# A change to a kernel

A Trainium2 kernel in raw Bass. Each change is traced through the code before it is run; then its result is given, and at the end why.

## The inputs

From the reference program:

~~~python
kernel_name = 'mk_metaformer_d2_conv_nchw1024_r4_6d2b71'
~~~

The reference program's inputs, by name, type and shape:

~~~text
x: float32 [16, 256, 16, 16]
L0_conv_conv_w: float32 [8, 8]
L0_conv_conv_b: float32 [8]
L0_conv_gn_w: float32 [8]
L0_conv_gn_b: float32 [8]
L0_ffn_gate_w: float32 [8, 256]
L0_ffn_w1: float32 [8, 512, 256]
L0_ffn_w2: float32 [8, 256, 512]
L0_ffn_w3: float32 [8, 512, 256]
L1_conv_weight: float32 [256, 256]
L1_conv_bias: float32 [256, 1]
L1_ffn_gate_w: float32 [256, 8]
L1_ffn_gate_b: float32 [8]
L1_ffn_w1: float32 [8, 256, 1024]
L1_ffn_b1: float32 [8, 1024]
L1_ffn_w2: float32 [8, 1024, 256]
L1_ffn_b2: float32 [8, 256]
~~~

## The kernel

This version passes the check below. Parts that the changes do not touch are left out, as marked.

~~~python
from contextlib import ExitStack
import concourse.bass as bass
from concourse import mybir
ALU = mybir.AluOpType
ACT = mybir.ActivationFunctionType
AX = mybir.AxisListType
F32 = mybir.dt.float32
F16 = mybir.dt.float16
I32 = mybir.dt.int32
U32 = mybir.dt.uint32
P = 128
NB, C, HW = 16, 256, 16
L = HW * HW
KC = C // P
HB = NB // 2
UT = L // P
NT = NB * UT
CG = 8
NG = P // CG
E = 8
FH = (512, 1024)
TILE = 256
TILES = (2 * NB * L + E * TILE) // TILE
GROUPS = TILES * TILE // P
XSCALE = 1024.0
BIG = 2.0 ** 14
def bass_metaformer(nc, x, conv_w, conv_b, gn_w, gn_b, gate0, w1, w2, w3, weight, bias,
                    gate1, gate1_b, v1, b1, v2, b2, out):
    ctx = ExitStack()
    with ctx:
        def sb(name, shape, dt=F32):
            return ctx.enter_context(nc.sbuf_tensor(name, shape, dt))
        def sem(name):
# ... lines 34 to 42 stand in the diff
        yb = bank[6]
        misc = bank[7]
        tok = sb("tok", [P, NT, C])
        region = sb("region", [P, 8192])
        wreg = sb("wreg", [P, 32768])
# ... lines 48 to 60 stand in the diff
        w1_s = wreg[:, 0:8192].bitcast(F16).rearrange("p (e k s n) -> p e k s n", e=E, k=KC, s=2)
        w3_s = wreg[:, 8192:16384].bitcast(F16).rearrange("p (e k s n) -> p e k s n", e=E, k=KC, s=2)
        w2_s = wreg[:, 16384:24576].bitcast(F16).rearrange("p (e c s n) -> p e c s n", e=E, c=4, s=2)
        stage0 = wreg[:, 24576:30720].rearrange("p (j m n) -> p j m n", j=2, m=3)
        PIECES = 32
# ... lines 66 to 80 left out
        xn = sb("xn", [P, 2, UT, C])
        xt = sb("xt", [P, 2, KC, L])
        ident = sb("ident", [P, P])
# ... lines 84 to 89 left out
        st = st_lg[:, 0:NT * 6].rearrange("p (t s) -> p t s", s=6)
        tmp = st_lg[:, NT * 6:].rearrange("p (q t) -> p q t", q=4)
        logits = st_lg[:, 0:NT * E].rearrange("p (t e) -> p t e", e=E)
        st_gn = xt[:, 0].rearrange("p k n -> p (k n)")[:, 0:384].rearrange("p (n s) -> p n s", s=6)
        x_cols = xt[:].rearrange("p j k n -> p (j k n)").bitcast(F16).rearrange(
            "p (j r s k n) -> p j r s k n", j=2, r=2, s=2, k=KC)
# ... lines 96 to 104 stand in the diff
        xn_all, xt_all = (v.rearrange("p j a c -> p (j a c)") for v in (xn[:], xt[:]))
        hot_lane = xn_all[:, 0:8 * P // 2].bitcast(F16).rearrange("p (b n) -> p b n", n=P)
        by_choice = lambda v: v.rearrange("p (k t) -> p k t", k=2)
        slot_i, lane_i, group_i = (by_choice(xn_all[:, 512 + 64 * q:576 + 64 * q].bitcast(U32)) for q in range(3))
# ... lines 109 to 111 left out
        hot_one = xt_all[:, 8 * GROUPS:12 * GROUPS].bitcast(F16).rearrange("p (b n) -> p b n", n=GROUPS)
        pad_f, sum_f, to_f = (xn_all[:, 704 + GROUPS * q:704 + GROUPS * (q + 1)] for q in range(3))
        conv1_wt = sb("conv1_wt", [P, KC, C])
        gate_w = sb("gate_w", [P, 2, KC, E])
# ... lines 116 to 121 stand in the diff
        bounds = sb("bounds", [P, E + 1], I32)
        routed = sb("routed", [P, C])
        moves = routed[:, 0:2 * GROUPS + 12].bitcast(U32).rearrange("p (g m) -> p g m", m=2)
        before16 = routed[:, 2 * GROUPS + 12:2 * GROUPS + 12 + P // 2].bitcast(F16)
# ... lines 126 to 129 left out
        lane = sb("lane", [P, 3])
# ... lines 131 to 135 left out
        fac = [sb("fac", [P, 3, E]), next(own1).rearrange("p (m e) -> p m e", m=3)]
# ... lines 137 to 140 left out
        step = sem("vector_step")
        consts = sem("consts")
        params = sem("params")
        x_loaded = [sem(f"x_loaded_{q}") for q in range(4)]
        x_turned, x_copied = sem2("x_turned"), sem2("x_copied")
        stats = sem("stats")
        var_ready, sd_ready = sem("var_ready"), sem("sd_ready")
        norm_order = {0: 1, 4: 2, 1: 3, 2: 4, 3: 5}
        xn_ready, xn_turned, xt_ready, xt_used = sem2("xn_ready"), sem2("xn_turned"), sem2("xt_ready"), sem2("xt_used")
        bd_ready, lines_ready, gates_psum, sig_ready = sem("bd_ready"), sem("lines_ready"), sem("gates_psum"), sem("sig_ready")
        signed, pool_mid, gated_by_pool = sem("signed"), sem("pool_mid"), sem("gated_by_pool")
        gated_mid, gn_stats = sem("gated_mid"), sem("gn_stats")
        logit_ready, logit_turned, logit_sub, logit_exp = sem("logit_ready"), sem("logit_turned"), sem("logit_sub"), sem("logit_exp")
# ... lines 154 to 160 stand in the diff
                body(i)
        def image_rows(v):
            return v.rearrange("p (b h w) -> p b h w", b=NB, h=HW)
# ... lines 164 to 170 left out
        def free(eng, semaphore, count):
            if not isinstance(count, int) or count > 0:
                eng.wait_ge(semaphore, count)
        scratch = wreg[:, 32256:32768]
        nat_loaded, nat_turned, nat_copied, bias_loaded = sem("nat_loaded"), sem("nat_turned"), sem("nat_copied"), sem("bias_loaded")
        small_psum, small_ready = sem("small_psum"), sem("small_ready")
        gates_loaded = sem("gates_loaded")
        two = lambda name: [sem(f"{name}{f}") for f in range(2)]
        rows_hi, rows_ready = sem2("rows_hi"), sem2("rows_ready")
        logits_kept, exp_in, exp_out = sem2("logits_kept"), two("exp_in"), two("exp_out")
        hots_ready, counts_psum, moves_ready, rows_stored = two("hots_ready"), two("counts_psum"), two("moves_ready"), two("rows_stored")
# ... lines 182 to 190 stand in the diff
        sum_loaded, summed, peak1_ready = [sem(f"sum_loaded{j}") for j in range(3)], sem("summed"), sem("peak1_ready")
        v_loaded, pieces_passed = sem2("v_loaded"), sem("pieces_passed")
        stage_loaded = sem2("stage_loaded")
        w_scale, w_turned, w_hi, w_lo = two("w_scale"), sem("w_turned"), sem("w_hi"), sem("w_lo")
        before_again = sem("before_again")
        fac_ready = two("fac_ready")
        xr_loaded, xc_ready = ([two(f"{name}{r}_") for r in range(2)] for name in ("xr_loaded", "xc_ready"))
        z_ready, silu_done, hid_ready, hi_ready, lo_ready = two("z_ready"), two("silu_done"), sem("hid_ready"), two("hi_ready"), two("lo_ready")
        y_ready, y_copied, y_free = two("y_ready"), two("y_copied"), two("y_free")
        bias_added, conv_added = sem2("bias_added"), sem2("conv_added")
# ... lines 201 to 207 left out
        def _(sp):
            for q in range(4):
                sp.dma_start(x_in[:, 4 * q:4 * q + 4].rearrange("p b k n -> p (b k) n"),
                             x[4 * q:4 * q + 4].rearrange("b (k p) l -> p (b k) l", p=P)).then_inc(x_loaded[q], 16)
            sp.dma_start(conv1_nat, weight.rearrange("(q p) i -> p q i", p=P)).then_inc(nat_loaded, 16)
            sp.dma_start(gate0_nat, gate0).then_inc(nat_loaded, 16)
            sp.dma_start(b1_nat, b1.rearrange("e (c n) -> (e c) n", n=P)).then_inc(nat_loaded, 16)
            sp.dma_start(small8[:, 0:CG], conv_w.rearrange("o i -> i o"), allow_slow_non_contiguous=True).then_inc(params, 16)
            for c, v in enumerate((conv_b, gn_w, gn_b)):
                sp.dma_start(small8[:, CG + c:CG + c + 1], v.rearrange("(c a) -> c a", a=1)).then_inc(params, 16)
            sp.dma_start(gate_w[:, 1], gate1.rearrange("(k p) e -> p k e", p=P)).then_inc(gates_loaded, 16)
            def load_stage0(e, j, loaded):
                for m, w in enumerate((w1, w3)):
                    sp.dma_start(stage0[:, j, m].rearrange("p (c d) -> p c d", c=4),
                                 w[bass.ds(e, 1)].rearrange("a (c p) d -> p (a c) d", p=P)).then_inc(loaded[j], 16)
                sp.dma_start(stage0[:, j, 2].rearrange("p (c h) -> p c h", c=KC),
                             w2[bass.ds(e, 1)].rearrange("a (c p) h -> p (a c) h", p=P)).then_inc(loaded[j], 16)
# ... lines 225 to 239 stand in the diff
                free(sp, summed, n - 2)
                load_half(sp, sum_in[:, n % 3], n % 2, n // 2).then_inc(sum_loaded[n % 3], 16)
            with sp.Fori(0, HB // 2 - 1) as h:
                for j in range(2):
                    store_rows(0, 2 * h + j)
                    sp.wait_ge(peak_ready, 2 * h + j + 1)
# ... lines 246 to 251 stand in the diff
                for j in range(2):
                    sp.wait_ge(w_turned, 6 * (2 * i + j - 1))
                    load_stage0(2 * i + j, j, stage_loaded)
            def turn_rows(f, n):
                for r in range(2):
# ... lines 257 to 263 stand in the diff
                                 split_v[e, :, q * 2 * FH[1]:(q + 1) * 2 * FH[1]]).then_inc(v_loaded[e % 2], 16)
            def turn_tiles(f):
                sp.wait_ge(moves_ready[f], 1)
# ... lines 267 to 269 left out
                for e in range(E):
                    with sp.Fori(edges[e], edges[e + 1]) as n:
                        sp.wait_ge(z_ready[f], 4 * n + 4)
                        turn_rows(f, n + 2)
                    if f == 1 and e < E - 2:
                        with sp.Fori(edges[e + 1], edges[e + 1] + 1) as m:
                            sp.wait_ge(y_ready[1], m)
# ... lines 277 to 302 stand in the diff
            ones, wide_i = scratch[:, 0:P], scratch[:, 2 * P:3 * P].bitcast(I32)
            nc.gpsimd.memset(ones, 1.0).then_inc(consts, 1)
            nc.gpsimd.memset(ident[:], 0.0).then_inc(consts, 1)
# ... lines 306 to 310 left out
            nc.gpsimd.iota(int_e[:, 1, 1:3], [[P, 2]], base=(2 * NT + 1) * P, channel_multiplier=1).then_inc(consts, 1)
            pool.wait_ge(consts, 8)
            nc.gpsimd.tensor_copy(count16[:], wide_i).then_inc(consts, 1)
            nc.gpsimd.tensor_copy(lane[:], int_e[:, 1, 0:3]).then_inc(consts, 1)
# ... lines 315 to 328 left out
            nc.gpsimd.tensor_copy(ident16[:], ident[:]).then_inc(consts, 1)
# ... lines 330 to 334 left out
            for n, (r, k) in enumerate(((0, 0), (0, 1), (1, 1))):
# ... lines 336 to 339 left out
                gate_by_rows(nc.gpsimd, r, k).then_inc(pool_mid, 1)
# ... lines 341 to 347 stand in the diff
                with pool.Fori(n, n + 1) as m:
                    waits(m)
# ... lines 350 to 352 left out
            def feed_experts(f):
                if f == 0:
                    pool.wait_ge(peak1_ready, 1)
                    nc.gpsimd.memset(piece_out[:, 2].rearrange("p m s n -> p (m s n)"), 0.0)
                    spread_peaks(1)
# ... lines 358 to 364 stand in the diff
                to, bias_of = ((gate_b[:], gate1_b), (b2_all, b2))[f]
                pool.dma_start(to, bias_of.partition_broadcast(P)).then_inc(y_free[f], 16)
                def put(n, copied):
                    pool.wait_ge(y_free[f], 32 * n + 16)
                    nc.gpsimd.tensor_copy(put_now[:], moves[:, bass.ds(2 * n, 2), 1]).then_inc(puts_copied[f], 1)
                    after(n, lambda m: pool.wait_ge(puts_copied[f], m + 1))
# ... lines 371 to 377 stand in the diff
                    nc.gpsimd.tensor_copy(fetch_now[:], moves[:, bass.ds(2 * n, 2), 0]).then_inc(fetches_copied[f], 1)
                    after(n, lambda m: pool.wait_ge(fetches_copied[f], m + 1))
# ... lines 380 to 387 stand in the diff
                with pool.Fori(0, total // 2) as p:
# ... lines 389 to 393 left out
                def all_done(m):
                    for r in range(2):
                        pool.wait_ge(xr_loaded[r][f], 16 * m + 48)
                    pool.wait_ge(y_free[f], 32 * m + 48)
# ... lines 398 to 415 left out
        def _(pe):
            def norm_turn(s, i, j):
                pe.wait_ge(xn_ready[j], HB * s + i + 1)
                free(pe, xt_ready[j], HB * s + i)
                to = turn[j][:].rearrange("p (k n) -> p k n", k=KC)
# ... lines 421 to 424 left out
            def turn_images(i):
                for j in range(2):
                    pe.wait_ge(x_loaded[i // 2], 16)
                    free(pe, x_copied[j], i)
                    to = turn[j][:].rearrange("p (h c) -> p h c", h=UT)
# ... lines 430 to 471 left out
            def turn_gated(i, j):
                pe.wait_ge(mix_out[j], i + 1)
                free(pe, mix_added[j], i)
                to = turn[j][:].rearrange("p (h c) -> p h c", h=UT)
# ... lines 476 to 536 left out
            def up(f, e, h, b):
                ws = (w1_s, w3_s) if f == 0 else (v_s,)
                for c in (2 * h, 2 * h + 1):
                    for m, w in enumerate(ws):
                        z, at = (zb[c], m) if f == 0 else (zb[h], c % 2)
                        to = z[:, at * TILE:(at + 1) * TILE]
# ... lines 543 to 607 left out
            with pe.Fori(1, HB - 1) as i:
                turn_ahead(i)
            for j in range(2):
                mix_channels(HB - 1, j)
# ... lines 612 to 628 stand in the diff
                act.wait_ge(var_ready, norm_order[s])
                r, v = (rstd[:], var[:]) if s < 4 else (rstd_gn, var_gn)
                act.activation(r, v, ACT.Sqrt).then_inc(sd_ready, 1)
            def copy_images(i):
                for j in range(2):
                    act.wait_ge(x_turned[j], i + 1)
                    act.activation(tok[:, bass.ds(4 * i + 2 * j, UT), :].rearrange("p h c -> p (h c)"),
                                   turn[j][:], ACT.Copy).then_inc(x_copied[j], 1)
            pairs(act, copy_images)
            act.wait_ge(nat_turned, 1)
            act.activation(conv1_wt[:].rearrange("p k c -> p (k c)"), zb[0][:], ACT.Copy).then_inc(nat_copied, 1)
            act.activation(gate_w[:, 0].rearrange("p k e -> p (k e)"), zb[1][:, 0:KC * E], ACT.Copy).then_inc(nat_copied, 1)
            act.activation(b1_t[:].rearrange("p e c -> p (e c)"), zb[1][:, 64:128], ACT.Copy).then_inc(nat_copied, 1)
            act.wait_ge(small_psum, 1)
            act.activation(small[:, 0:CG + 3], misc[:, 0:CG + 3], ACT.Copy).then_inc(small_ready, 1)
# ... lines 644 to 675 left out
            def to_columns(s, i, j):
                act.wait_ge(xn_turned[j], HB * s + i + 1)
                free(act, xt_used[j], HB * (s - 1) + i)
                act.activation(xt[:, j].rearrange("p k n -> p (k n)"), turn[j][:], ACT.Copy).then_inc(xt_ready[j], 1)
            def route(f):
                deviation(2 * f + 1)
                def units(i):
                    for j in range(2):
                        act.wait_ge(xn_ready[j], HB * (2 * f + 1) + i + 1)
                        act.activation(rows[:, bass.ds(4 * i + 2 * j, UT), 0:C], xn[:, j], ACT.Copy, scale=XSCALE
                                       ).then_inc(rows_hi[j], 1)
                        to_columns(2 * f + 1, i, j)
# ... lines 688 to 693 stand in the diff
                        if b % 2 == 0:
                            act.activation(hot_group[:, b, 0], hot_one[:, b], ACT.Copy, scale=lane[:, 0:1])
                        act.activation(hot_group[:, b, 1], hot_one[:, b], ACT.Copy,
                                       scale=id_f[:, b % 2, bass.ds(4 * i + b // 2, 1)]).then_inc(ids_listed, 1)
# ... lines 698 to 705 left out
            def split_hi(n):
                with act.Fori(n, n + 1) as m:
                    act.wait_ge(piece_loaded, 32 * m + 32)
                for m in range(2):
                    act.activation(piece_out[:, bass.ds(n % 3, 1), m, 0].rearrange("p j n -> p (j n)"),
                                   piece_in[:, bass.ds(n % 2, 1), m].rearrange("p j n -> p (j n)"), ACT.Copy,
                                   scale=scl[1][:, bass.ds(n % PIECES // 4, 1), m:m + 1].rearrange("p a b -> p (a b)")
# ... lines 713 to 720 left out
            def experts(f, edges):
                halves = FH[f] // (2 * P)
                act.wait_ge(fac_ready[f], 1)
                for e in range(E):
                    with act.Fori(edges[e], edges[e + 1]) as n:
                        for h in range(halves):
                            if f == 0:
                                for c in (2 * h, 2 * h + 1):
                                    act.wait_ge(z_ready[0], 2 * halves * n + c + 1)
                                    act.activation(gate_act[:, h, (c % 2) * TILE:(c % 2 + 1) * TILE], zb[c][:, 0:TILE], ACT.Silu,
                                                   scale=fac[f][:, 0, e:e + 1]).then_inc(silu_done[f], 1)
# ... lines 732 to 735 left out
                            else:
                                act.wait_ge(z_ready[1], halves * n + h + 1)
                                for c in range(2):
                                    last = act.activation(gate_act[:, h, c * TILE:(c + 1) * TILE], zb[h][:, c * TILE:(c + 1) * TILE],
                                                          ACT.Silu, bias=b1_t[:, e, 2 * h + c:2 * h + c + 1], scale=fac[f][:, 0, e:e + 1])
                                last.then_inc(silu_done[f], 1)
                        if f == 0:
                            split_hi(n)
# ... lines 744 to 751 stand in the diff
            edges = []
            for e in range(E):
                for q in range(6):
                    act.wait_ge(w_turned, 6 * e + q + 1)
                    m, k = divmod(q, 2)
                    to = (w1_s, w3_s)[m][:, e, k, 0, :] if m < 2 else w2_s[:, e, 2 * k:2 * k + 2, 0, :]
                    src = zb[q][:] if m < 2 else turn[k][:].rearrange("p (c n) -> p c n", c=2)
                    act.activation(to, src, ACT.Copy, scale=scl[0][:, e, m:m + 1]).then_inc(w_hi, 1)
# ... lines 760 to 768 left out
            with act.Fori(0, HB) as i:
                for j in range(2):
# ... lines 771 to 788 stand in the diff
            def chain(ins):
                done[0] += 1
                ins.then_inc(step, 1)
                dve.wait_ge(step, done[0])
            def deviations(s, count, eps):
# ... lines 794 to 801 left out
                dve.tensor_scalar(v, b[0], eps, None, ALU.add).then_inc(var_ready, 1)
# ... lines 803 to 934 left out
            def route(f):
# ... lines 936 to 942 left out
                def units(i, i_odd, before=None):
# ... lines 944 to 949 left out
                    for j in range(2):
                        dve.wait_ge(rows_hi[j], HB * f + i + 1)
                        at = rows[:, bass.ds(4 * i + 2 * j, UT), :]
# ... lines 953 to 966 left out
                if f == 1:
                    dve.wait_ge(y_free[0], 16)
                    chain(dve.tensor_tensor(lg, logits, over_t(gate_b[:]), ALU.add))
                chain(dve.tensor_reduce(red[:, 0, :], lg, AX.X, ALU.max))
                dve.tensor_tensor(lg, lg, over_e(red[:, 0, :]), ALU.subtract).then_inc(exp_in[f], 1)
# ... lines 972 to 983 left out
                dve.tensor_tensor(hots16[:], hot1, hot2, ALU.add).then_inc(hots_ready[f], 1)
                if f == 0:
                    chain(dve.tensor_tensor(red[:, 0, :], top[:, 0, :], top[:, 1, :], ALU.add))
# ... lines 987 to 995 stand in the diff
                chain(dve.memset(eq, 1.0))
                for e in range(E):
                    last = dve.tensor_tensor_scan(incl[:, :, e], eq[:, :, e], tot[:, :, e], 0.0, ALU.mult, ALU.add)
# ... lines 999 to 1024 left out
                def lists(i):
                    for b in range(8):
                        q, k = divmod(b, 2)
                        at = lambda v: v[:, k, bass.ds(4 * i + q, 1)]
# ... lines 1029 to 1034 left out
                        dve.tensor_scalar(hot_one[:, b], count16[:, 0:GROUPS], at(group_f), None, ALU.is_equal).then_inc(listed, 1)
# ... lines 1036 to 1039 left out
                for h in range(2):
                    chain(dve.tensor_scalar(by_half(pad_f, h), by_half(id_sum, h), 0.0, lane[:, 1 + h:2 + h],
                                            ALU.is_equal, ALU.mult))
# ... lines 1043 to 1052 stand in the diff
                dve.wait_ge(peak_spread[f], 1)
                chain(dve.tensor_scalar(at(pw).bitcast(U32), at(peak_all).bitcast(U32), 0x7F800000, None, ALU.bitwise_and))
                chain(dve.tensor_scalar(at(pw), at(pw), 2.0 ** -40, None, ALU.max))
                chain(dve.reciprocal(at(inv), at(pw)))
                dve.tensor_scalar(at(scl), at(inv), BIG, None, ALU.mult).then_inc(w_scale[f], 1)
                dve.wait_ge(w_scale[f], 1)
            def peaks1():
                dve.wait_ge(summed, 2 * PIECES)
                dve.tensor_reduce(peak[1][:, :, 2], b1_t[:], AX.X, ALU.max, apply_absolute_value=True)
                dve.tensor_reduce(peak[1][:, :, 0:2].rearrange("p e m -> p m e"),
                                  sum_piece.rearrange("p m (e q) -> p m e q", e=E), AX.X, ALU.max).then_inc(peak1_ready, 1)
# ... lines 1064 to 1072 left out
            def lows0(e):
                for q in range(6):
                    m, k = divmod(q, 2)
                    dve.wait_ge(w_hi, 6 * e + q + 1)
                    if m < 2:
                        to, hi = ((w1_s, w3_s)[m][:, e, k, s_, :] for s_ in (1, 0))
                        src = zb[q][:]
                    else:
                        to, hi = (w2_s[:, e, 2 * k:2 * k + 2, s_, :] for s_ in (1, 0))
                        src = turn[k][:].rearrange("p (c n) -> p c n", c=2)
                    dve.scalar_tensor_tensor(to, src, scl[0][:, e, m:m + 1], hi, ALU.mult, ALU.subtract).then_inc(w_lo, 1)
            def factors(f):
# ... lines 1085 to 1090 left out
                else:
                    chain(dve.tensor_scalar(fac[f][:, 0], p[0], 2.0 ** -24, None, ALU.mult))
                    chain(dve.scalar_tensor_tensor(per_e[:, 0], p[2], 2.0 ** -8, p[0], ALU.mult, ALU.max))
                    chain(dve.reciprocal(per_e[:, 1], per_e[:, 0]))
                    chain(dve.tensor_scalar(fac[f][:, 1], per_e[:, 1], 2.0 ** 5, None, ALU.mult))
# ... lines 1096 to 1105 stand in the diff
                            to_hi, to_lo = (v[:, 2 * h:2 * h + 2].rearrange("p c n -> p (c n)") for v in (hid_hi, hid_lo))
                            if f == 0:
# ... lines 1108 to 1122 left out
                        if f == 1:
                            dve.wait_ge(y_ready[f], n + 1)
# ... lines 1125 to 1147 stand in the diff
            scales(1)
# ... lines 1149 to 1154 left out
            dve.wait_ge(w_lo, 6 * E)
# ... lines 1156 to 1172 stand in the diff
                for j in range(2):
# ... lines 1174 to 1176 left out
                    dve.tensor_tensor(t, t, zb[j][:], ALU.add).then_inc(conv_added[j], 1)
# ... lines 1178 to 1186 left out
            add_mixed(HB - 1)
# ... lines 1188 to 1198 stand in the diff
def kernel(**inputs):
# ... lines 1200 to 1216 left out
~~~

## The check

Each version is built for the chip and then run in the instruction-level simulator with its race detector on. The run must end, and the outputs must be finite and agree with the reference within bounds. A version can fail by a data race, a semaphore race, a deadlock, NaN or inf, wrong values, a read of memory that it has not written, or a refusal by the build. The simulator fills memory that was never written with NaN and refuses most reads of bytes that still belong to an earlier tile.

## Change 1, to the kernel above

~~~diff
--- before.py
+++ after.py
@@ -34,9 +34,9 @@
             return ctx.enter_context(nc.semaphore(name))
         def sem2(name):
             return [sem(f"{name}_{j}") for j in range(2)]
-        rows_x = [nc.dram_tensor(f"rows_x{f}", (NT * P, 2 * C), F16, kind="Internal").ap() for f in range(2)]
+        rows_x = [nc.dram_tensor(f"rows_x{f}", (NT * P, C + 4), U32, kind="Internal").ap() for f in range(2)]
         split_v = nc.dram_tensor("split_v", (E, P, 8 * FH[1]), F16, kind="Internal").ap()
-        rows_y = [nc.dram_tensor(f"rows_y{f}", ((2 * NT + 2) * P, C), F32, kind="Internal").ap() for f in range(2)]
+        rows_y = [nc.dram_tensor(f"rows_y{f}", ((NT + 2) * P, C), F32, kind="Internal").ap() for f in range(2)]
         bank = [ctx.enter_context(nc.psum_tensor(f"bank{n}", [P, 512], F32)) for n in range(8)]
         turn = bank[0:2]
         zb = bank[2:6]
@@ -48,13 +48,20 @@
         line = region[:, 0:2048].rearrange("p (r k b l) -> p r k b l", r=2, k=KC, b=NB)
         sig = region[:, 2048:4096].rearrange("p (r k b l) -> p r k b l", r=2, k=KC, b=NB)
         rows = region[:, :].bitcast(F16).rearrange("p (t c) -> p t c", t=NT)
+        rows_bits = region[:, :].bitcast(U32).rearrange("p (t c) -> p t c", t=NT)
         gate_act = region[:, 0:2048].rearrange("p (h n) -> p h n", h=4)
         hid_hi = region[:, 2048:3072].bitcast(F16).rearrange("p (c n) -> p c n", n=TILE)
         hid_lo = region[:, 3072:4096].bitcast(F16).rearrange("p (c n) -> p c n", n=TILE)
         hid = region[:, 6144:7168].rearrange("p (h n) -> p h n", h=2)
-        b2_all = region[:, 5632:7680].rearrange("p (e c) -> p e c", e=E)
-        x_rows = region[:, 4096:5120].bitcast(F16).rearrange("p (j g c) -> p j g c", j=2, g=2)
-        y_rows = region[:, 5120:5632].rearrange("p (g c) -> p g c", g=2)
+        b2_all = region[:, 5648:7696].rearrange("p (e c) -> p e c", e=E)
+        x_rows = region[:, 4096:5136].bitcast(F16).rearrange("p (j g c) -> p j g c", j=2, g=2)
+        x_bits = region[:, 4096:5136].bitcast(U32).rearrange("p (j g c) -> p j g c", j=2, g=2)
+        x_weights = region[:, 4096:5136].rearrange("p (j g c) -> p j g c", j=2, g=2)[:, :, :, C:C + 2]
+        y_rows = region[:, 5136:5648].rearrange("p (g c) -> p g c", g=2)
+        choice = region[:, 7696:7696 + 2 * GROUPS + 4].rearrange("p (n k) -> p n k", k=2)
+        weighed = region[:, 7864:7872].rearrange("p (j g k) -> p j g k", j=2, g=2)
+        weights = region[:, 7872:7876].rearrange("p (j g) -> p j g", j=2)
+        factors_y = region[:, 7876:7880].rearrange("p (j g) -> p j g", j=2)
         g = wreg[:, 0:8192].rearrange("p (k n) -> p k n", k=KC)
         gated = wreg[:, 8192:24576].rearrange("p (r k n) -> p r k n", r=2, k=KC)
         x_in = wreg[:, 16384:24576].rearrange("p (b k n) -> p b k n", b=NB, k=KC)
@@ -96,9 +103,6 @@
         conv1_nat = xn[:, 0].rearrange("p a c -> p (a c)").rearrange("p (q i) -> p q i", q=KC)
         gate0_nat = xt[0:E, 1].rearrange("p k n -> p (k n)")[:, 0:C]
         b1_nat = xt[0:64, 1].rearrange("p k n -> p (k n)")[:, C:C + P]
-        gath0 = [[xn[:, 0], xn[:, 1], xt[:, 0], xt[:, 1]],
-                 [wreg[:, 14336 + 512 * n:14848 + 512 * n].rearrange("p (a c) -> p a c", a=2) for n in range(4)]]
-        gath1 = [wreg[:, 512 * n:512 * n + 512].rearrange("p (a c) -> p a c", a=2) for n in range(4)]
         quart = [v[:, j, h] for v in (xn, xt) for j in range(2) for h in range(2)]
         ex, hot1, hot2, eq, slot_f, incl, tot = (q.rearrange("p (t e) -> p t e", e=E) for q in quart[1:])
         hots16 = quart[0][:, 0:NT * E // 2].bitcast(F16).rearrange("p (t e) -> p t e", e=E)
@@ -116,6 +120,7 @@
         gate_b = sb("gate_b", [P, E])
         rank = sb("rank", [P, E])
         top = sb("top", [P, 4, NT])
+        tok_w = top[:, 2:4, :].rearrange("p k t -> p (k t)").rearrange("p (t k) -> p t k", k=2)
         red = sb("red", [P, 2, NT])
         per_e = sb("per_e", [P, 4, E])
         int_e = sb("int_e", [P, 2, E], I32)
@@ -154,7 +159,7 @@
         soft_ready, soft_turned, shift_ready, shift_psum = sem("soft_ready"), sem("soft_turned"), sem("shift_ready"), sem("shift_psum")
         mix_ready, mix_psum, mix_sig, mix_out = sem2("mix_ready"), sem2("mix_psum"), sem2("mix_sig"), sem2("mix_out")
         mix_turned, mix_added = sem2("mix_turned"), sem2("mix_added")
-        fin_turned, fin_copied, fin_stored = sem2("fin_turned"), sem2("fin_copied"), sem2("fin_stored")
+        fin_turned, fin_copied, fin_stored = sem("fin_turned"), sem("fin_copied"), [sem(f"fin_stored_{n}") for n in range(4)]
         def pairs(eng, body, first=0):
             body(first)
             with eng.Fori(first + 1, HB) as i:
@@ -182,9 +187,10 @@
         listed, list_taken = sem("listed"), sem("list_taken")
         fetches_copied, puts_copied = two("fetches_copied"), two("puts_copied")
         ids_listed = sem("ids_listed")
-        y_used = [sem(f"y_used_{n}") for n in range(4)]
-        y_gathered = [[sem(f"y_gathered_{n}") for n in range(4)], x_loaded]
-        y_half = two("y_half")
+        tok_loaded = [[sem(f"tok_loaded_{n}") for n in range(4)], x_loaded]
+        y_half = sem("y_half")
+        weights_kept, weighed_ready, weights_ready, factors_y_ready = (two("weights_kept"), two("weighed_ready"),
+                                                                       two("weights_ready"), sem("factors_y_ready"))
         peak_ready, peak_spread = sem("peak_ready"), two("peak_spread")
         scan0_loaded = sem2("scan0_loaded")
         piece_loaded, piece_hi, piece_lo, piece_stored = sem("piece_loaded"), sem("piece_hi"), sem("piece_lo"), sem("piece_stored")
@@ -225,15 +231,19 @@
             def store_rows(f, i):
                 for j in range(2):
                     sp.wait_ge(rows_ready[j], HB * f + i + 1)
-                sp.dma_start(rows_x[f][bass.ds(i * 4 * P, 4 * P)].rearrange("(t p) c -> p t c", p=P),
-                             rows[:, bass.ds(4 * i, 4), :]).then_inc(rows_stored[f], 16)
-            def load_outputs(f, i, side=0):
-                by_token = rows_y[f][0:2 * NT * P].rearrange("(k t p) c -> p k t c", k=2, p=P)
-                for q in range(4):
-                    free(sp, y_used[q], HB * f + i - (1 - f))
-                    sp.dma_start((gath0[side], gath1)[f][q],
-                                 by_token[:, :, bass.ds(4 * i + q, 1), :].rearrange("p k t c -> p (k t) c")
-                                 ).then_inc(y_gathered[side][q], 16)
+                at = bass.ds(i * 4 * P, 4 * P)
+                sp.dma_start(rows_x[f][at, 0:C].rearrange("(t p) c -> p t c", p=P),
+                             rows_bits[:, bass.ds(4 * i, 4), :]).then_inc(rows_stored[f], 16)
+                sp.dma_start(rows_y[f][at].rearrange("(t p) c -> p t c", p=P),
+                             tok[:, bass.ds(4 * i, 4), :]).then_inc(rows_stored[f], 16)
+            def store_spare(f):
+                sp.dma_start(rows_y[f][NT * P:].rearrange("(t p) c -> p t c", p=P), tok[:, 0:2, :]).then_inc(rows_stored[f], 16)
+            def load_tokens(f):
+                for i in range(HB):
+                    if i >= 4:
+                        sp.wait_ge(tok_loaded[f][i % 4], 16 + 16 * f)
+                    sp.dma_start(tok[:, 4 * i:4 * i + 4, :], rows_y[f][i * 4 * P:(i + 1) * 4 * P].rearrange("(t p) c -> p t c", p=P)
+                                 ).then_inc(tok_loaded[f][i % 4], 16)
             for j in range(2):
                 load_stage0(j, j, scan0_loaded)
             for n in range(2 * PIECES):
@@ -246,6 +256,8 @@
                     load_stage0(2 * h + j + 2, j, scan0_loaded)
             for j in range(2):
                 store_rows(0, HB - 2 + j)
+                if j:
+                    store_spare(0)
                 sp.wait_ge(peak_ready, E - 1 + j)
                 load_stage0(j, j, stage_loaded)
             with sp.Fori(1, E // 2) as i:
@@ -257,7 +269,7 @@
                     free(sp, xc_ready[r][f], 16 * n)
                     sp.wait_ge(xr_loaded[r][f], 16 * (n + 1))
                     to = x_cols[:, bass.ds(n % 2, 1), r].rearrange("p j s k n -> p (j s k) n")
-                    sp.dma_start_transpose(to, x_rows[:, bass.ds(n % 2, 1), r].rearrange("p j c -> p (j c)")).then_inc(xc_ready[r][f], 16)
+                    sp.dma_start_transpose(to, x_rows[:, bass.ds(n % 2, 1), r, 0:2 * C].rearrange("p j c -> p (j c)")).then_inc(xc_ready[r][f], 16)
             def load_v(e):
                 for q in range(4):
                     sp.dma_start(v_s[:, e % 2, q].rearrange("p m s n -> p (m s n)"),
@@ -277,26 +289,26 @@
                         load_v(e + 2)
                 return edges[E]
             total = turn_tiles(0)
+            even = total // 2 * 2
+            for waited, each, more in ((y_free[0], 32, 48), (xr_loaded[0][0], 16, 48), (xr_loaded[1][0], 16, 48)):
+                with sp.Fori(even, even + 1) as m:
+                    sp.wait_ge(waited, each * m + more)
+            load_tokens(0)
             for waited, each, more in ((piece_loaded, 32, 32), (piece_stored, 16, 16), (xc_ready[0][0], 16, 32),
                                        (xc_ready[1][0], 16, 32)):
                 with sp.Fori(total, total + 1) as m:
                     sp.wait_ge(waited, each * m + more)
-            even = total // 2 * 2
-            for waited, each, more in ((xr_loaded[0][0], 16, 48), (xr_loaded[1][0], 16, 48), (y_free[0], 32, 48)):
-                with sp.Fori(even, even + 1) as m:
-                    sp.wait_ge(waited, each * m + more)
             sp.dma_start(bias_rows[:], bias.rearrange("c a -> (c a)").partition_broadcast(P)).then_inc(bias_loaded, 16)
-            for i in range(HB):
-                load_outputs(0, i, i % 2)
             for e in range(2):
                 load_v(e)
             with sp.Fori(0, HB) as i:
                 store_rows(1, i)
+            store_spare(1)
             total = turn_tiles(1)
             for r in range(2):
                 sp.wait_ge(xc_ready[r][1], 16 * total + 32)
             sp.wait_ge(y_free[1], total // 2 * 64 + 48)
-            pairs(sp, lambda i: load_outputs(1, i))
+            load_tokens(1)
         CONSTS = 17
         @block.gpsimd
         def _(pool):
@@ -341,7 +353,7 @@
                 pool.wait_ge(pool_mid, n + 1)
                 gate_by_columns(nc.gpsimd, r, k).then_inc(gated_by_pool, 1)
             def fetch(f, b, r, row_list):
-                nc.gpsimd.indirect_dma_start(x_rows[:, b, r, :], None, rows_x[f],
+                nc.gpsimd.indirect_dma_start(x_bits[:, b, r, :], None, rows_x[f],
                                              bass.IndirectOffsetOnAxis(ap=row_list, axis=0)
                                              ).then_inc(xr_loaded[r][f], 16)
             def after(n, waits):
@@ -358,7 +370,8 @@
                     pool.wait_ge(peak_ready, E)
                     spread_peaks(0)
                 pool.wait_ge(moves_ready[f], 1)
-                pool.wait_ge(rows_stored[f], 16 * HB)
+                pool.wait_ge(rows_stored[f], 32 * HB + 16)
+                pool.wait_ge(weights_kept[f], 17)
                 for r in range(2):
                     fetch(f, 0, r, first_rows[:, r:r + 1])
                 total = pool.value_load(bounds[0:1, E:E + 1], min_val=E, max_val=TILES)
@@ -371,7 +384,7 @@
                     after(copied, lambda m: pool.wait_ge(y_copied[f], m))
                     for g_ in range(2):
                         nc.gpsimd.indirect_dma_start(rows_y[f], bass.IndirectOffsetOnAxis(ap=put_now[:, g_:g_ + 1], axis=0),
-                                                     y_rows[:, g_, :], None).then_inc(y_free[f], 16)
+                                                     y_rows[:, g_, :], None, compute_op=ALU.add).then_inc(y_free[f], 16)
                 def fetch_next(n, b):
                     for r in range(2):
                         pool.wait_ge(xr_loaded[r][f], 16 * n + 16)
@@ -380,8 +393,10 @@
                     for r in range(2):
                         if isinstance(n, int):
                             free(pool, xc_ready[r][f], 16 * n)
+                            free(pool, weights_ready[f], n)
                         else:
                             after(n, lambda m: pool.wait_ge(xc_ready[r][f], 16 * m))
+                            after(n, lambda m: pool.wait_ge(weights_ready[f], m))
                         fetch(f, b, r, fetch_now[:, r:r + 1])
                 fetch_next(0, 1)
                 fetch_next(1, 0)
@@ -612,17 +627,14 @@
             pe.wait_ge(gates_loaded, 16)
             routing(1)
             experts(1, [edge(e) for e in range(E + 1)])
-            def turn_result(i):
-                for j in range(2):
+            for u in range(NB):
+                pe.wait_ge(tok_loaded[1][u // 2 % 4], 32 + 16 * (u // 8))
+                free(pe, fin_copied, u - 1)
+                to = turn[u % 2][:].rearrange("p (k n) -> p k n", k=KC)
+                for k in range(KC):
                     for h in range(UT):
-                        pe.wait_ge(y_used[2 * j + h], HB + i + 1)
-                    free(pe, fin_copied[j], i)
-                    to = turn[j][:].rearrange("p (k n) -> p k n", k=KC)
-                    for k in range(KC):
-                        for h in range(UT):
-                            last = pe.transpose(to[:, k, h * P:(h + 1) * P], xn[:, j, h, k * P:(k + 1) * P], ident[:])
-                    last.then_inc(fin_turned[j], 1)
-            pairs(pe, turn_result)
+                        last = pe.transpose(to[:, k, h * P:(h + 1) * P], tok[:, 2 * u + h, k * P:(k + 1) * P], ident[:])
+                last.then_inc(fin_turned, 1)
         @block.scalar
         def _(act):
             def deviation(s):
@@ -688,6 +700,9 @@
                 pairs(act, units)
                 act.wait_ge(exp_in[f], 1)
                 act.activation(ex, logits, ACT.Exp).then_inc(exp_out[f], 1)
+                act.wait_ge(weights_kept[f], 1)
+                act.dma_start(rows_x[f].rearrange("(t p) c -> p t c", p=P)[:, :, C:C + 2], tok_w.bitcast(U32)
+                              ).then_inc(weights_kept[f], 16)
                 with act.Fori(0, HB) as i:
                     for b in range(8):
                         act.wait_ge(listed, 8 * HB * f + 8 * i + b + 1)
@@ -744,8 +759,18 @@
                             move_pieces(n)
                             act.wait_ge(y_ready[f], n + 1)
                             act.wait_ge(y_free[f], 32 * n + 16)
-                            act.activation(y_rows.rearrange("p g c -> p (g c)"), yb[:], ACT.Copy, scale=fac[f][:, 2, e:e + 1]
-                                           ).then_inc(y_copied[f], 1)
+                            act.wait_ge(factors_y_ready, n + 1)
+                            for g_ in range(2):
+                                last = act.activation(y_rows[:, g_, :], yb[:, g_ * C:(g_ + 1) * C], ACT.Copy,
+                                                      scale=factors_y[:, bass.ds(n % 2, 1), g_:g_ + 1].rearrange("p a b -> p (a b)"))
+                            last.then_inc(y_copied[f], 1)
+                        else:
+                            act.wait_ge(y_half, n + 1)
+                            act.wait_ge(weights_ready[f], n + 1)
+                            for g_ in range(2):
+                                last = act.activation(y_rows[:, g_, :], y_rows[:, g_, :], ACT.Copy,
+                                                      scale=weights[:, bass.ds(n % 2, 1), g_:g_ + 1].rearrange("p a b -> p (a b)"))
+                            last.then_inc(y_copied[f], 1)
             route(0)
             act.wait_ge(w_scale[0], 1)
             edge = lambda e: act.value_load(bounds[0:1, e:e + 1], min_val=0, max_val=TILES)
@@ -771,18 +796,16 @@
                     to_columns(2, i, j)
             route(1)
             experts(1, [edge(e) for e in range(E + 1)])
-            def store_result(i):
-                for j in range(2):
-                    act.wait_ge(fin_turned[j], i + 1)
-                    free(act, fin_stored[j], 16 * i)
-                    act.activation(xt[:, j].rearrange("p k n -> p (k n)"), turn[j][:], ACT.Copy).then_inc(fin_copied[j], 1)
-                for j in range(2):
-                    act.wait_ge(fin_copied[j], i + 1)
-                    act.dma_start(out[bass.ds(2 * i + j, 1)].rearrange("a (k p) l -> p (a k) l", p=P), xt[:, j]
-                                  ).then_inc(fin_stored[j], 16)
-            pairs(act, store_result)
-            for j in range(2):
-                act.wait_ge(fin_stored[j], 16 * HB)
+            for u in range(NB):
+                to = (xt, xn)[u % 4 // 2][:, u % 2].rearrange("p a b -> p (a b)")
+                act.wait_ge(fin_turned, u + 1)
+                free(act, fin_stored[u % 4], u // 4 * 16)
+                act.activation(to, turn[u % 2][:], ACT.Copy).then_inc(fin_copied, 1)
+                act.wait_ge(fin_copied, u + 1)
+                act.dma_start(out[u:u + 1].rearrange("a (k p) l -> p (a k) l", p=P), to.rearrange("p (k n) -> p k n", k=KC)
+                              ).then_inc(fin_stored[u % 4], 16)
+            for n in range(4):
+                act.wait_ge(fin_stored[n], 16 * NB // 4)
         @block.vector
         def _(dve):
             done = [0]
@@ -987,9 +1010,10 @@
                     chain(dve.tensor_scalar(red[:, 0, :], red[:, 0, :], 1e-8, None, ALU.add))
                     chain(dve.reciprocal(red[:, 1, :], red[:, 0, :]))
                     for k in range(2):
-                        chain(dve.tensor_tensor(top[:, 2 + k, :], top[:, k, :], red[:, 1, :], ALU.mult))
+                        last = dve.tensor_tensor(tok_w[:, :, k], top[:, k, :], red[:, 1, :], ALU.mult)
                 else:
-                    chain(dve.tensor_copy(top[:, 2:4, :], top[:, 0:2, :]))
+                    last = dve.tensor_copy(tok_w.rearrange("p t k -> p k t"), top[:, 0:2, :])
+                last.then_inc(weights_kept[f], 1)
                 dve.wait_ge(counts_psum[f], 1)
                 pre = misc[:, 0:NT * E].rearrange("p (t e) -> p t e", e=E)
                 chain(dve.tensor_copy(tot, misc[:, NT * E:2 * NT * E].rearrange("p (t e) -> p t e", e=E)))
@@ -1043,10 +1067,15 @@
                 chain(dve.scalar_tensor_tensor(sum_f, id_sum, float(P), pad_f, ALU.mult, ALU.add))
                 chain(dve.tensor_tensor(pad_f, sum_f, lane_sum, ALU.add))
                 chain(dve.tensor_scalar(to_f, pad_f, -float(P), None, ALU.add))
-                chain(dve.tensor_copy(moves[:, 0:GROUPS, 1], to_f))
+                dve.wait_ge(rows_stored[f], 32 * HB + 16)
+                chain(dve.memset(choice, 0.0))
+                for k, op in enumerate((ALU.is_lt, ALU.is_ge)):
+                    chain(dve.tensor_scalar(choice[:, 0:GROUPS, k], to_f, float(NT * P), None, op))
+                chain(dve.scalar_tensor_tensor(pad_f, choice[:, 0:GROUPS, 1], -float(NT * P), to_f, ALU.mult, ALU.add))
+                chain(dve.tensor_copy(moves[:, 0:GROUPS, 1], pad_f))
                 chain(dve.tensor_scalar(moves[:, 0:GROUPS - 2, 0], moves[:, 2:GROUPS, 1], NT * P - 1, None, ALU.bitwise_and))
                 chain(dve.memset(moves[:, GROUPS - 2:GROUPS + 6, 0], 0))
-                chain(dve.tensor_scalar(moves[:, GROUPS:GROUPS + 2, 1], lane[:, 1:3], -float(P), None, ALU.add))
+                chain(dve.tensor_scalar(moves[:, GROUPS:GROUPS + 2, 1], lane[:, 1:3], -float((NT + 1) * P), None, ALU.add))
                 dve.tensor_scalar(first_rows[:], moves[:, 0:2, 1], NT * P - 1, None, ALU.bitwise_and).then_inc(moves_ready[f], 1)
             def scales(f):
                 at = lambda v: v[f][:].rearrange("p e m -> p (e m)")
@@ -1096,10 +1125,25 @@
                     last = dve.scalar_tensor_tensor(fac[f][:, 2], per_e[:, 0], 2.0 ** -19, p[1], ALU.mult, ALU.mult)
                 last.then_inc(fac_ready[f], 1)
                 dve.wait_ge(fac_ready[f], 1)
+            def pick_weights(f, n):
+                for r in range(2):
+                    dve.wait_ge(xr_loaded[r][f], 16 * n + 16)
+                side = n if isinstance(n, int) else n % 2
+                one = lambda v: v[:, bass.ds(side, 1)]
+                dve.tensor_tensor(one(weighed), one(x_weights), choice[:, bass.ds(2 * n, 2), :].rearrange("p (j g) k -> p j g k", j=1),
+                                  ALU.mult).then_inc(weighed_ready[f], 1)
+                dve.wait_ge(weighed_ready[f], n + 1)
+                dve.tensor_reduce(one(weights), one(weighed), AX.X, ALU.add).then_inc(weights_ready[f], 1)
             def experts(f, edges):
                 halves = FH[f] // (2 * P)
+                dve.wait_ge(y_free[f], 16)
+                pick_weights(f, 0)
                 for e in range(E):
                     with dve.Fori(edges[e], edges[e + 1]) as n:
+                        if f == 0:
+                            dve.wait_ge(weights_ready[f], n + 1)
+                            dve.tensor_scalar(factors_y[:, bass.ds(n % 2, 1), :], weights[:, bass.ds(n % 2, 1), :],
+                                              fac[f][:, 2, e:e + 1], None, ALU.mult).then_inc(factors_y_ready, 1)
                         for h in range(halves):
                             if f == 1:
                                 dve.wait_ge(silu_done[f], halves * n + h + 1)
@@ -1125,23 +1169,12 @@
                             dve.wait_ge(y_free[f], 32 * n + 16)
                             dve.scalar_tensor_tensor(y_rows, yb[:].rearrange("p (g c) -> p g c", g=2), fac[f][:, 2, e:e + 1],
                                                      b2_all[:, e].unsqueeze(1).to_broadcast([P, 2, C]), ALU.mult, ALU.add
-                                                     ).then_inc(y_copied[f], 1)
+                                                     ).then_inc(y_half, 1)
+                        else:
+                            dve.wait_ge(y_free[f], 32 * n + 16)
+                        pick_weights(f, n + 1)
                         if f == 0:
                             split_lo(n)
-            def combine(f, i, j, to, side=0):
-                row = lambda t: tok[:, bass.ds(t, 1), :].rearrange("p a c -> p (a c)")
-                y = lambda q: (gath0[side], gath1)[f][q]
-                w = lambda t, k: top[:, 2 + k, bass.ds(t, 1)]
-                for q in (2 * j, 2 * j + 1):
-                    t = 4 * i + q
-                    dve.wait_ge(y_gathered[side][q], 8 * (i - side) + 16 + 16 * side if f == 0 else 8 * HB + 16 * (i + 1))
-                    dve.scalar_tensor_tensor(row(t), y(q)[:, 0], w(t, 0), row(t), ALU.mult, ALU.add).then_inc(y_half[f], 1)
-                for h in range(UT):
-                    q = 2 * j + h
-                    t = 4 * i + q
-                    dve.wait_ge(y_half[f], t + 1)
-                    dve.scalar_tensor_tensor(row(t) if to is None else to[:, h], y(q)[:, 1], w(t, 1), row(t),
-                                             ALU.mult, ALU.add).then_inc(y_used[q], 1)
             peaks1()
             route(0)
             scales(0)
@@ -1156,17 +1189,12 @@
             for f in range(2):
                 factors(f)
             experts(0, edges)
-            def combine_tiles(i, side):
-                for j in range(2):
-                    combine(0, i, j, None, side)
+            with dve.Fori(0, 2) as i:
                 for q in range(4):
-                    dve.wait_ge(y_used[q], i + 1)
-                    t = 4 * i + q
-                    dve.bn_stats(st[:, bass.ds(t, 1), :].rearrange("p a b -> p (a b)"),
-                                 tok[:, bass.ds(t, 1), :].rearrange("p a b -> p (a b)")).then_inc(stats, 1)
-            with dve.Fori(0, E // 2) as h:
-                for side in range(2):
-                    combine_tiles(2 * h + side, side)
+                    dve.wait_ge(tok_loaded[0][q], 16 * i + 16)
+                    for h in range(4):
+                        dve.bn_stats(st[:, bass.ds(16 * i + 4 * q + h, 1), :].rearrange("p a b -> p (a b)"),
+                                     tok[:, bass.ds(16 * i + 4 * q + h, 1), :].rearrange("p a b -> p (a b)")).then_inc(stats, 1)
             dve.wait_ge(stats, NT * 3)
             deviations(2, C, 1e-6)
             def add_mixed(i):
@@ -1188,11 +1216,6 @@
             dve.wait_ge(stats, NT * 4)
             route(1)
             experts(1, [edge(e) for e in range(E + 1)])
-            def final_units(i):
-                for j in range(2):
-                    free(dve, fin_turned[j], i)
-                    combine(1, i, j, xn[:, j])
-            pairs(dve, final_units)
 _INS = ["x", "L0_conv_conv_w", "L0_conv_conv_b", "L0_conv_gn_w", "L0_conv_gn_b", "L0_ffn_gate_w", "L0_ffn_w1",
         "L0_ffn_w2", "L0_ffn_w3", "L1_conv_weight", "L1_conv_bias", "L1_ffn_gate_w", "L1_ffn_gate_b", "L1_ffn_w1",
         "L1_ffn_b1", "L1_ffn_w2", "L1_ffn_b2"]
~~~

### Trace

1. The hunks in order.
- rows_x becomes U32 rows of C+4 words. rows_y shrinks to (NT+2)*P rows.
- Region views: x_rows 4096:5136, y_rows 5136:5648, b2_all 5648:7696, choice 7696:7860, and weighed, weights and factors_y in 7864:7880.
- The gath buffers go. tok_w relays out `top[:, 2:4]`. Semaphores tok_loaded, weights_kept, weighed_ready, weights_ready and factors_y_ready arrive; y_half and the fin ones change shape.
- SP stores tok into rows_y, adds a spare store and reloads tok. Its end-of-phase waits are reordered.
- Pool fetches wider rows and scatters with `compute_op=ALU.add`.
- PE and ACT get an unrolled output loop. ACT stores the weights and scales y.
- DVE computes choice and new moves, adds pick_weights, and loses combine.

2. Shapes. TILES = (8192+2048)/256 = 40, so GROUPS = 80. x_rows has 1040 words = 2*2*260, or 520 halves per row; `0:2 * C` takes 512. rows_bits is 8192/32 = 256 words, matching `rows_x[f][at, 0:C]`. choice has 164 words, or 82 pairs, ending at 7860. Of the region views listed in step 1, from x_rows to factors_y, none overlaps another: hid (6144:7168, f=0) and b2_all (f=1) serve different phases. Views in omitted lines cannot be checked.

3. Row numbers. lane columns 1 and 2 are 65*128+p and 66*128+p. A pad in to_f is therefore 8192+p or 8320+p; minus 4096 it gives 4096+p or 4224+p, inside 34*128 = 4352. Real slots 0..8191 fold to 0..4095. The tail pair subtracts 33*128 and gives the same two spare rows. Masking with 4095 gives valid fetch rows.

4. Can accumulates collide? The Trainium skill's DMA page says duplicate destinations in one accumulate lose addends, and that an accumulate must wait for any earlier DMA on its bytes. One tile belongs to one expert, and a token's two choices are different experts, so real rows are unique across both groups; pads differ by lane and by half. Between tiles, `pool.wait_ge(y_free[f], 32 * n + 16)` requires every earlier put to be complete. Initial rows are covered by `rows_stored[f], 32 * HB + 16`: 8*32+16 = 272 increments, including store_spare.

5. Does DVE's new wait on rows_stored close a cycle with SP? SP's last store for f=0 needs peak_ready at 7. `scales(0)` waits on peak_spread, for which Pool needs peak_ready = E. peaks1 does not increment it, and the code from the new wait to `first_rows` is printed without it. So the peaks precede the wait or belong to another engine, and no cycle forms. choice is written only after this wait, when rows has been stored.

6. weights_kept: DVE adds 1, ACT waits 1, its DMA adds 16, Pool waits 17. Only the sum reaches 17. The DMA page advises a dedicated semaphore that starts at 0, which this one breaks; the count remains unambiguous, though a builder check is conceivable. Columns C:C+2 are disjoint from SP's 0:C.

7. Fetch reads columns C+2 and C+3, which nobody writes. They travel as U32, and x_weights reads only C:C+2, so NaN filler reaches no arithmetic. A strict DRAM check remains a small risk.

8. pick_weights. Trip 0 waits xr_loaded 16. In trip n, pick(n+1) waits 16n+32, which fetch_next(n) supplies after put(n-2). fetch_next(1,0) refills buffer 0 after weights_ready ≥ 1; generally, weights_ready ≥ n frees tile n-1. The last pick is tile total; fetched tiles run to even+2. choice index 2*40..81 exists and is zero. No deadlock appears.

9. Parity reuse. In f=0, factors_y at n overwrites n-2; DVE waited y_free 32(n-1)+16 in trip n-1, so put n-2 finished and ACT had read it. In f=1, weights n+1 overwrites n-1 after y_free 32n+16, so put n-1 finished. ACT's in-place scaling follows `y_half`; the next DVE write follows y_free.

10. tok reload. y_free reaches 16+32(even+1) = 32*even+48, so all puts are in before the load. For f=0, DVE waits 16 then 32 per semaphore, and units 16i+4q+h match load 4i+q. For f=1, x_loaded starts at 16, the first load gives 32 and the second 48; PE waits 32+16*(u//8). Stats adds NT.

11. The moved xc_ready wait. It used to precede loads that reached stats. Now load_tokens precedes it, so the tok_loaded → stats → xn_turned chain to ACT's `to_columns(2, ...)` write of xt does not carry it. turn_rows up to total+1 writes x_cols, which is xt. Pool's xc waits stop at even+1, so the last transpose is not covered there. Printed code passes the wait on through the later bias_loaded. The consumers of bias_loaded and the start of the norm stage are left out, so this stays open.

12. Transpose source. Rows r sit 1040 bytes apart, and 1040 mod 32 = 16. The DMA page lists 32-byte SBUF alignment for the transpose; the old pitch of 1024 met it. Whether this concerns the source and is checked is not settled by the printed lines. This is a second open risk.

13. Output. PE's turn[u%2] waits fin_copied u-1, so u-2 has been copied. ACT's four buffers wait 16*(u//4), and the final wait of 64 equals 4 stores. SP's xc wait for f=1 precedes load_tokens, so xt is free there.

14. Weighing. Counts, indices and values agree; no certain fault appears. The riskiest new access is the read-modify-write scatter, closed by the y_free wait and rows_stored 272. The open points are the last transpose against xt (a race) and the 16-byte offset (a refusal). The forecast leans to a pass.

Verdict before the run: it passes the check (chance of passing: 62 in 100).

### Result

The version read memory that it had not written, or went out of bounds.

~~~text
RuntimeError: Attempt to read data for DRAM tensor rows_x0 accessed memory that's partially uninitialized
~~~

## Trying a fix

Step 7 named this fault and called it a small risk: Pool's `fetch` gathers all C+4 = 260 words of each `rows_x0` row, but SP stores words 0:256 and ACT stores 256:258, leaving words 258 and 259 unwritten, which makes the read "partially uninitialized".

~~~diff
--- before.py
+++ after.py
@@ -35,5 +35,5 @@
         def sem2(name):
             return [sem(f"{name}_{j}") for j in range(2)]
-        rows_x = [nc.dram_tensor(f"rows_x{f}", (NT * P, C + 4), U32, kind="Internal").ap() for f in range(2)]
+        rows_x = [nc.dram_tensor(f"rows_x{f}", (NT * P, C + 2), U32, kind="Internal").ap() for f in range(2)]
         split_v = nc.dram_tensor("split_v", (E, P, 8 * FH[1]), F16, kind="Internal").ap()
         rows_y = [nc.dram_tensor(f"rows_y{f}", ((NT + 2) * P, C), F32, kind="Internal").ap() for f in range(2)]
@@ -354,5 +354,5 @@
                 gate_by_columns(nc.gpsimd, r, k).then_inc(gated_by_pool, 1)
             def fetch(f, b, r, row_list):
-                nc.gpsimd.indirect_dma_start(x_bits[:, b, r, :], None, rows_x[f],
+                nc.gpsimd.indirect_dma_start(x_bits[:, b, r, 0:C + 2], None, rows_x[f],
                                              bass.IndirectOffsetOnAxis(ap=row_list, axis=0)
                                              ).then_inc(xr_loaded[r][f], 16)
~~~

Both `rows_x` tensors become 258 words wide, exactly the words stored, and each gather moves 258 words into a 260-word SBUF slot. The transpose reads the first 256 and `x_weights` the next two, so the two spare SBUF words stay unread. The counts and region offsets do not change. The remaining risks are the late transpose against `xt` from step 11 and the 16-byte offset from step 12, which the first run may have hidden. Chance of passing: 77 in 100.

The patched version passed the check.

The run confirms that, with rows of `C + 2` words, the fetch reads only stored words; the patched version was not run on a chip. This cures the fault and adds no wait. It gives up only the two padding words, so a DRAM row is 1032 bytes instead of 1040. The other place to mend is ACT's store, which could fill `C:C + 4` from a source four words wide.

## Why change 1 failed

The rule is the stated check's: a run fails by a read of memory that it has not written, and a DMA that only copies such words is already a read. Before the change a row held `2 * C` F16 values and SP's one store wrote all of them, so the fetch found no gap.

By the printed code a chip would not get wrong values from this: the transpose takes halves `0:2 * C` and `x_weights` takes words `C:C + 2`, so the two padding words reach no arithmetic. No run on a chip is shown.

The trace in hindsight. Step 7 found the exact words ("columns C+2 and C+3, which nobody writes") and then, because no arithmetic uses them, kept the check's refusal only as "a small risk", although the stated check lists a read of memory that the version has not written among the failures. Comparing the full row that `fetch` reads with the two stored ranges settled it before the run, since the very first fetch already reads the gap. Step 14 then left this out of its open points, and its "no certain fault appears" is false: the unwritten words of step 7 were a certain fault under the stated check.

The suspicion of step 12, a source pitch of 1040 bytes against the 32-byte alignment that the Trainium skill's DMA page lists, is not removed by the repair. The patched version keeps that SBUF pitch, and it was built and passed the check, so the feared refusal did not come; a chip was not run. Step 11's ordering of the last transpose is also unchanged there, and no race was reported.

To carry over. When a DRAM row is widened and several DMAs fill parts of it, add up the written word ranges and compare them with the full width that each later DMA reads. Padding that a DMA only copies, and that is never used in arithmetic, still counts as a read for this checker.
